# A change to a kernel

A Trainium2 kernel in raw Bass. Each change is traced through the code before it is run; then its result is given, and at the end why.

## The reference

~~~python
import numpy as np
import jax
import jax.numpy as jnp
def _softmax(x, axis=-1):
    return jax.nn.softmax(x, axis=axis)
def _gelu(x):
    return jax.nn.gelu(x, approximate=True)
def _silu(x):
    return jax.nn.silu(x)
def _sigmoid(x):
    return jax.nn.sigmoid(x)
def _layernorm(x, axis=-1, eps=1e-05):
    m = jnp.mean(x, axis=axis, keepdims=True)
    v = jnp.var(x, axis=axis, keepdims=True)
    return (x - m) / jnp.sqrt(v + eps)
def _scatter_add(tgt, idx, src, axis=0):
    return tgt.at[idx].add(src)
def _segment_sum(src, seg, n):
    return jax.ops.segment_sum(src, seg, n)
kernel_name = 'mk_cond_resid_d1_seqx_r4_102d6b'
def setup_inputs(seed: int=0):
    np.random.seed(seed)
    _w = jnp.asarray
    def _rec_inputs():
        import jax
        import jax.numpy as jnp
        _rk = jax.random.key(seed)
        x = -7.109e-05 + 0.9999 * jax.random.normal(jax.random.fold_in(_rk, 1), (64, 64, 512), jnp.float32)
        _lenS = 64 - jax.random.randint(jax.random.fold_in(_rk, 7), (64,), 0, max(1, 64 // 4) + 1, jnp.int32)
        _lenS2 = 64 - jax.random.randint(jax.random.fold_in(_rk, 8), (64,), 0, max(1, 64 // 4) + 1, jnp.int32)
        itok_B_1_198 = jax.random.randint(jax.random.fold_in(_rk, 11), (64,), 1, 199, jnp.int32)
        return (x, itok_B_1_198)
    x, itok_B_1_198 = _rec_inputs()
    def _L0_cond_setup():
        import jax, jax.numpy as jnp
        import numpy as np
        B, C, T = (128, 64, 512)
        S, D = (200, 64)
        key = jax.random.key(seed)
        k1, k2, k3 = jax.random.split(key, 3)
        x = jax.random.normal(k1, (B, C, T), dtype=jnp.float32)
        conditions = jax.random.randint(k2, (B,), 0, S, dtype=jnp.int64)
        weights = jax.random.normal(k3, (S, C, D), dtype=jnp.float32) / jnp.sqrt(jnp.float32(C))
        return {'x': x, 'conditions': conditions, 'weights': weights}
    _L0_cond_all = _L0_cond_setup()
    _L0_cond_in = {k: v for k, v in _L0_cond_all.items() if k in ('weights',)}
    del _L0_cond_all
    return {'x': x, 'itok_B_1_198': itok_B_1_198, 'L0_cond_weights': _L0_cond_in['weights']}
def reference(x, itok_B_1_198, L0_cond_weights):
    import jax
    import jax.numpy as jnp
    def _L0_cond_ref(x, conditions, weights):
        import jax, jax.numpy as jnp
        import numpy as np
        B, C, T = (128, 64, 512)
        S, D = (200, 64)
        w = weights[conditions]
        return jnp.einsum('bct,bcd->bdt', x, w)
    x = x + _L0_cond_ref(x, itok_B_1_198, L0_cond_weights)
    return x
_drawn_inputs = setup_inputs
def setup_inputs(seed=0):
    import zlib
    import numpy as np
    out = dict(_drawn_inputs(seed))
    spreads = {}
    factors = {}
    for name, (base, spread) in spreads.items():
        noise = np.random.default_rng([zlib.crc32(name.encode()), seed]).standard_normal(out[name].shape)
        drawn = base * np.exp(spread * noise) if base else spread * noise
        out[name] = jnp.asarray(drawn.astype(out[name].dtype))
    for name, factor in factors.items():
        out[name] = (out[name] * factor).astype(out[name].dtype)
    return out
~~~

## The kernel

This version passes the check below.

~~~python
import concourse.bass as bass
from concourse import mybir
from contextlib import ExitStack
PAIR = 2
def conditioned_residual_kernel(nc: bass.Bass, x: bass.AP, conditions: bass.AP, table: bass.AP, out: bass.AP):
    fp32 = mybir.dt.float32
    i32 = mybir.dt.int32
    ALU = mybir.AluOpType
    P, PAIRS, T = x.shape
    C = D = P // PAIR
    Q = 32
    K = C // Q
    TURNS = PAIRS // 4
    SETS = 2
    LAST = TURNS - 1
    TILED = TURNS // 2
    ctx = ExitStack()
    with ctx:
        def sbuf(name, shape, dtype):
            return ctx.enter_context(nc.sbuf_tensor(name, shape, dtype))
        def semaphore(name):
            return ctx.enter_context(nc.semaphore(name))
        x_sb = sbuf("x_sb", [P, PAIRS, T], fp32)
        y_sb = sbuf("y_sb", [P, PAIRS, T], fp32)
        condition = sbuf("condition", [1, PAIR, Q], i32)
        row_along = sbuf("row_along", [1, PAIR, K, Q], fp32)
        one = sbuf("one", [1, 1], fp32)
        piece = sbuf("piece", [P, K], fp32)
        table_row = sbuf("table_row", [P, 1], i32)
        gathered = sbuf("gathered", [P, D * Q], fp32)
        w_all = sbuf("w_all", [P, D, PAIRS], fp32)
        w_diag = sbuf("w_diag", [P, PAIRS - 4 * TILED, PAIR * D], fp32)
        product = [[ctx.enter_context(nc.psum_tensor(f"product{s}_{h}", [P, 2, T], fp32)) for h in range(PAIR)]
                   for s in range(SETS)]
        x_loaded = [semaphore(f"x_loaded{turn}") for turn in range(TURNS)]
        condition_loaded = semaphore("condition_loaded")
        one_set = semaphore("one_set")
        rows_along = semaphore("rows_along")
        rows_spread = semaphore("rows_spread")
        pieces_set = semaphore("pieces_set")
        rows_known = semaphore("rows_known")
        w_gathered = semaphore("w_gathered")
        identity_added = semaphore("identity_added")
        w_ready = semaphore("w_ready")
        w_zeroed = semaphore("w_zeroed")
        w_placed = semaphore("w_placed")
        multiplied = semaphore("multiplied")
        moved_by_act = semaphore("moved_by_act")
        moved_by_dve = semaphore("moved_by_dve")
        stored = semaphore("stored")
        def halves(h):
            return slice(h * C, (h + 1) * C)
        def pairs_of(turn):
            return slice(4 * turn, 4 * turn + 4)
        def round_of(turn, j):
            return slice(4 * turn + 2 * j, 4 * turn + 2 * j + 2)
        def transfers(sp):
            for turn in range(TURNS):
                sp.dma_start(x_sb[:, pairs_of(turn), :], x[:, pairs_of(turn), :]).then_inc(x_loaded[turn], 16)
            for turn in range(LAST):
                sp.wait_ge(moved_by_act, turn + 1)
                sp.wait_ge(moved_by_dve, turn + 1)
                sp.dma_start(out[:, pairs_of(turn), :], y_sb[:, pairs_of(turn), :]).then_inc(stored, 16)
            for j in range(2):
                sp.wait_ge(moved_by_act, TURNS + j)
                sp.wait_ge(moved_by_dve, TURNS + j)
                sp.dma_start(out[:, round_of(LAST, j), :], y_sb[:, round_of(LAST, j), :]).then_inc(stored, 16)
            sp.wait_ge(stored, 16 * (TURNS + 1))
        def on_act(act):
            act.dma_start(condition[:, :, :], conditions).then_inc(condition_loaded, 16)
            for turn in range(TURNS):
                if turn < TILED:
                    later = slice(4 * turn, 4 * turn + 4)
                    act.wait_ge(w_ready, 1)
                    for h in range(PAIR):
                        nc.scalar.copy(w_diag[halves(h), later, h * D:(h + 1) * D],
                                       w_all[halves(h), :, pairs_of(TILED + turn)].rearrange("p d n -> p n d")
                                       ).then_inc(w_placed, 1)
                if turn < LAST:
                    act.wait_ge(multiplied, turn + 1)
                    nc.scalar.copy(y_sb[:, 4 * turn:4 * turn + 2, :], product[turn % SETS][0][:, :, :]
                                   ).then_inc(moved_by_act, 1)
            for j in range(2):
                act.wait_ge(multiplied, TURNS + j)
                nc.scalar.copy(y_sb[:, 4 * LAST + 2 * j, :], product[LAST % SETS][j][:, 0, :]).then_inc(moved_by_act, 1)
        def on_pool(pool):
            for q in range(P // Q):
                nc.gpsimd.memset(piece[q * Q:(q + 1) * Q, 0:1], float(1 - q % K)).then_inc(pieces_set, 1)
            pool.wait_ge(pieces_set, 2 * (P // Q))
            nc.gpsimd.memset(w_diag[halves(1), :, 0:D], 0.0).then_inc(w_zeroed, 1)
            pool.wait_ge(rows_known, 1)
            nc.gpsimd.indirect_dma_start(gathered[:, :], None, table,
                                         bass.IndirectOffsetOnAxis(ap=table_row[:, 0:1], axis=0)
                                         ).then_inc(w_gathered, 16)
        def on_pe(pe):
            pe.wait_ge(one_set, 1)
            pe.wait_ge(rows_along, K)
            nc.tensor.matmul(product[0][0][:, 0, 0:1], row_along[:, :, :, :].rearrange("one h k n -> one (h k n)"),
                             one[:, :], start=True, stop=True).then_inc(rows_spread, 1)
            pe.wait_ge(w_ready, 1)
            for turn in range(TURNS):
                pe.wait_ge(x_loaded[turn], 16)
                if turn >= SETS:
                    pe.wait_ge(moved_by_act, turn - SETS + 1)
                    pe.wait_ge(moved_by_dve, turn - SETS + 1)
                if turn == TILED:
                    pe.wait_ge(w_zeroed, 2)
                if turn >= TILED:
                    pe.wait_ge(w_placed, PAIR * (turn - TILED + 1))
                for j in range(2):
                    for g in range(2):
                        n = 4 * turn + 2 * j + g
                        if turn >= TILED:
                            product_of = nc.tensor.matmul(product[turn % SETS][j][:, g, :], w_diag[:, n - 4 * TILED, :],
                                                          x_sb[:, n, :], start=True, stop=True)
                            continue
                        for h in range(PAIR):
                            product_of = nc.tensor.matmul(product[turn % SETS][h][halves(g), j, :],
                                                          w_all[halves(h), :, n], x_sb[halves(h), n, :],
                                                          start=True, stop=True)
                    if turn == LAST or j == 1:
                        product_of.then_inc(multiplied, 1)
        def on_dve(dve):
            nc.vector.memset(w_diag[halves(0), :, D:PAIR * D], 0.0).then_inc(w_zeroed, 1)
            nc.vector.memset(one[:, :], 1.0).then_inc(one_set, 1)
            for q in range(P // Q):
                nc.vector.memset(piece[q * Q:(q + 1) * Q, 1:2], float(q % K)).then_inc(pieces_set, 1)
            dve.wait_ge(condition_loaded, 16)
            for k in range(K):
                nc.vector.tensor_scalar(row_along[:, :, k, :], condition[:, :, :], float(K), float(k), ALU.mult, ALU.add
                                        ).then_inc(rows_along, 1)
            dve.wait_ge(rows_spread, 1)
            nc.vector.tensor_copy(table_row[:, :], product[0][0][:, 0, 0:1]).then_inc(rows_known, 1)
            dve.wait_ge(w_gathered, 16)
            diagonal = bass.AP(gathered, 0, [[D * Q, P], [Q + 1, Q], [Q * Q, K]])
            nc.vector.tensor_tensor(diagonal, diagonal, piece[:, :].unsqueeze(1).to_broadcast([P, Q, K]), ALU.add
                                    ).then_inc(identity_added, 1)
            dve.wait_ge(identity_added, 1)
            nc.vector.transpose(w_all[:, :, :], gathered[:, :].rearrange("p (d c) -> p d c", d=D)
                                ).then_inc(w_ready, 1)
            for turn in range(LAST):
                dve.wait_ge(multiplied, turn + 1)
                nc.vector.tensor_copy(y_sb[:, 4 * turn + 2:4 * turn + 4, :], product[turn % SETS][1][:, :, :]
                                      ).then_inc(moved_by_dve, 1)
            for j in range(2):
                dve.wait_ge(multiplied, TURNS + j)
                nc.vector.tensor_copy(y_sb[:, 4 * LAST + 2 * j + 1, :], product[LAST % SETS][j][:, 1, :]
                                      ).then_inc(moved_by_dve, 1)
        transfers(nc.sync)
        on_act(nc.scalar)
        on_pool(nc.gpsimd)
        on_pe(nc.tensor)
        on_dve(nc.vector)
def kernel(x, itok_B_1_198, L0_cond_weights):
    import numpy as np
    import concourse.bacc as bacc
    from concourse.bass_utils import run_bass_kernel_spmd
    nc = bacc.Bacc("TRN2", target_bir_lowering=False, num_devices=1)
    B, C, T = x.shape
    S, _, D = L0_cond_weights.shape
    Q = 32
    x_laid = np.asarray(x).reshape(B // PAIR, PAIR, C, T).transpose(1, 2, 0, 3).reshape(PAIR * C, B // PAIR, T)
    table = np.asarray(L0_cond_weights).reshape(S, C // Q, Q, D).transpose(0, 1, 3, 2).reshape(S * (C // Q), D * Q)
    arrays = {"x": np.ascontiguousarray(x_laid),
              "conditions": np.ascontiguousarray(np.asarray(itok_B_1_198).reshape(1, B // PAIR, PAIR).transpose(0, 2, 1)),
              "weights": np.ascontiguousarray(table)}
    args = [nc.dram_tensor(name, a.shape, mybir.dt.from_np(a.dtype), kind="ExternalInput").ap()
            for name, a in arrays.items()]
    out = nc.dram_tensor("out", x_laid.shape, mybir.dt.float32, kind="ExternalOutput").ap()
    conditioned_residual_kernel(nc, *args, out)
    result = run_bass_kernel_spmd(nc, [arrays], core_ids=[0])
    laid = np.asarray(result.results[0]["out"])
    tiled = laid[:, :B // 4].reshape(2, D, B // 16, PAIR, 2, T).transpose(2, 4, 0, 3, 1, 5).reshape(B // 2, D, T)
    whole = laid[:, B // 4:].reshape(PAIR, D, B // 4, T).transpose(2, 0, 1, 3).reshape(B // 2, D, T)
    return np.concatenate([tiled, whole])
~~~

## The check

Each version is built for the chip and then run in the instruction-level simulator with its race detector on. The run must end, and the outputs must be finite and agree with the reference within bounds. A version can fail by a data race, a semaphore race, a deadlock, NaN or inf, wrong values, a read of memory that it has not written, or a refusal by the build. The simulator fills memory that was never written with NaN and refuses most reads of bytes that still belong to an earlier tile. The race detector takes semaphore waits and drains, with what follows from them, as order. Queue order serves between TensorE's matmuls and transposes, except in the row-tile case below; on another engine it does not order a compute instruction's write after an earlier compute instruction's read, whatever the distance. It also counts as data races, when nothing orders them, two engines on one PSUM bank and 32-partition quadrant, reads included; two matmuls from different row tiles of one tiling mode into one bank and quadrant; and two Pool instructions in which different Q7 cores both read or both write the same 16 partitions, the cores being counted from each operand's start partition. A wait on an engine's compute instruction covers its earlier compute instructions. Most reads of SBUF or PSUM bytes last written under another tensor's name are refused, padding included.

## Change 1, to the kernel above

~~~diff
--- before.py
+++ after.py
@@ -25,6 +25,7 @@
         condition = sbuf("condition", [1, PAIR, Q], i32)
         row_along = sbuf("row_along", [1, PAIR, K, Q], fp32)
         one = sbuf("one", [1, 1], fp32)
+        zero = sbuf("zero", [P, 1], fp32)
         piece = sbuf("piece", [P, K], fp32)
         table_row = sbuf("table_row", [P, 1], i32)
         gathered = sbuf("gathered", [P, D * Q], fp32)
@@ -35,6 +36,7 @@
         x_loaded = [semaphore(f"x_loaded{turn}") for turn in range(TURNS)]
         condition_loaded = semaphore("condition_loaded")
         one_set = semaphore("one_set")
+        zero_set = semaphore("zero_set")
         rows_along = semaphore("rows_along")
         rows_spread = semaphore("rows_spread")
         pieces_set = semaphore("pieces_set")
@@ -43,7 +45,8 @@
         identity_added = semaphore("identity_added")
         w_ready = semaphore("w_ready")
         w_zeroed = semaphore("w_zeroed")
-        w_placed = semaphore("w_placed")
+        w_placed_by_act = semaphore("w_placed_by_act")
+        w_placed_by_dve = semaphore("w_placed_by_dve")
         multiplied = semaphore("multiplied")
         moved_by_act = semaphore("moved_by_act")
         moved_by_dve = semaphore("moved_by_dve")
@@ -54,7 +57,7 @@
             return slice(4 * turn, 4 * turn + 4)
         def round_of(turn, j):
             return slice(4 * turn + 2 * j, 4 * turn + 2 * j + 2)
-        def transfers(sp):
+        def on_sync(sp):
             for turn in range(TURNS):
                 sp.dma_start(x_sb[:, pairs_of(turn), :], x[:, pairs_of(turn), :]).then_inc(x_loaded[turn], 16)
             for turn in range(LAST):
@@ -66,16 +69,19 @@
                 sp.wait_ge(moved_by_dve, TURNS + j)
                 sp.dma_start(out[:, round_of(LAST, j), :], y_sb[:, round_of(LAST, j), :]).then_inc(stored, 16)
             sp.wait_ge(stored, 16 * (TURNS + 1))
-        def on_act(act):
+        def on_scalar(act):
             act.dma_start(condition[:, :, :], conditions).then_inc(condition_loaded, 16)
+            act.wait_ge(zero_set, 1)
+            for h in range(PAIR):
+                nc.scalar.copy(w_diag[halves(h), :, (1 - h) * D:(2 - h) * D],
+                               zero[halves(h), :].unsqueeze(2).to_broadcast([C, PAIRS - 4 * TILED, D])
+                               ).then_inc(w_zeroed, 1)
+            act.wait_ge(w_ready, 1)
             for turn in range(TURNS):
                 if turn < TILED:
-                    later = slice(4 * turn, 4 * turn + 4)
-                    act.wait_ge(w_ready, 1)
-                    for h in range(PAIR):
-                        nc.scalar.copy(w_diag[halves(h), later, h * D:(h + 1) * D],
-                                       w_all[halves(h), :, pairs_of(TILED + turn)].rearrange("p d n -> p n d")
-                                       ).then_inc(w_placed, 1)
+                    nc.scalar.copy(w_diag[halves(0), pairs_of(turn), 0:D],
+                                   w_all[halves(0), :, pairs_of(TILED + turn)].rearrange("p d n -> p n d")
+                                   ).then_inc(w_placed_by_act, 1)
                 if turn < LAST:
                     act.wait_ge(multiplied, turn + 1)
                     nc.scalar.copy(y_sb[:, 4 * turn:4 * turn + 2, :], product[turn % SETS][0][:, :, :]
@@ -83,16 +89,14 @@
             for j in range(2):
                 act.wait_ge(multiplied, TURNS + j)
                 nc.scalar.copy(y_sb[:, 4 * LAST + 2 * j, :], product[LAST % SETS][j][:, 0, :]).then_inc(moved_by_act, 1)
-        def on_pool(pool):
+        def on_gpsimd(pool):
             for q in range(P // Q):
                 nc.gpsimd.memset(piece[q * Q:(q + 1) * Q, 0:1], float(1 - q % K)).then_inc(pieces_set, 1)
-            pool.wait_ge(pieces_set, 2 * (P // Q))
-            nc.gpsimd.memset(w_diag[halves(1), :, 0:D], 0.0).then_inc(w_zeroed, 1)
             pool.wait_ge(rows_known, 1)
             nc.gpsimd.indirect_dma_start(gathered[:, :], None, table,
                                          bass.IndirectOffsetOnAxis(ap=table_row[:, 0:1], axis=0)
                                          ).then_inc(w_gathered, 16)
-        def on_pe(pe):
+        def on_tensor(pe):
             pe.wait_ge(one_set, 1)
             pe.wait_ge(rows_along, K)
             nc.tensor.matmul(product[0][0][:, 0, 0:1], row_along[:, :, :, :].rearrange("one h k n -> one (h k n)"),
@@ -106,7 +110,8 @@
                 if turn == TILED:
                     pe.wait_ge(w_zeroed, 2)
                 if turn >= TILED:
-                    pe.wait_ge(w_placed, PAIR * (turn - TILED + 1))
+                    pe.wait_ge(w_placed_by_act, turn - TILED + 1)
+                    pe.wait_ge(w_placed_by_dve, turn - TILED + 1)
                 for j in range(2):
                     for g in range(2):
                         n = 4 * turn + 2 * j + g
@@ -120,8 +125,8 @@
                                                           start=True, stop=True)
                     if turn == LAST or j == 1:
                         product_of.then_inc(multiplied, 1)
-        def on_dve(dve):
-            nc.vector.memset(w_diag[halves(0), :, D:PAIR * D], 0.0).then_inc(w_zeroed, 1)
+        def on_vector(dve):
+            nc.vector.memset(zero[:, :], 0.0).then_inc(zero_set, 1)
             nc.vector.memset(one[:, :], 1.0).then_inc(one_set, 1)
             for q in range(P // Q):
                 nc.vector.memset(piece[q * Q:(q + 1) * Q, 1:2], float(q % K)).then_inc(pieces_set, 1)
@@ -131,6 +136,7 @@
                                         ).then_inc(rows_along, 1)
             dve.wait_ge(rows_spread, 1)
             nc.vector.tensor_copy(table_row[:, :], product[0][0][:, 0, 0:1]).then_inc(rows_known, 1)
+            dve.wait_ge(pieces_set, 2 * (P // Q))
             dve.wait_ge(w_gathered, 16)
             diagonal = bass.AP(gathered, 0, [[D * Q, P], [Q + 1, Q], [Q * Q, K]])
             nc.vector.tensor_tensor(diagonal, diagonal, piece[:, :].unsqueeze(1).to_broadcast([P, Q, K]), ALU.add
@@ -138,7 +144,12 @@
             dve.wait_ge(identity_added, 1)
             nc.vector.transpose(w_all[:, :, :], gathered[:, :].rearrange("p (d c) -> p d c", d=D)
                                 ).then_inc(w_ready, 1)
+            dve.wait_ge(w_ready, 1)
             for turn in range(LAST):
+                if turn < TILED:
+                    nc.vector.tensor_copy(w_diag[halves(1), pairs_of(turn), D:PAIR * D],
+                                          w_all[halves(1), :, pairs_of(TILED + turn)].rearrange("p d n -> p n d")
+                                          ).then_inc(w_placed_by_dve, 1)
                 dve.wait_ge(multiplied, turn + 1)
                 nc.vector.tensor_copy(y_sb[:, 4 * turn + 2:4 * turn + 4, :], product[turn % SETS][1][:, :, :]
                                       ).then_inc(moved_by_dve, 1)
@@ -146,11 +157,11 @@
                 dve.wait_ge(multiplied, TURNS + j)
                 nc.vector.tensor_copy(y_sb[:, 4 * LAST + 2 * j + 1, :], product[LAST % SETS][j][:, 1, :]
                                       ).then_inc(moved_by_dve, 1)
-        transfers(nc.sync)
-        on_act(nc.scalar)
-        on_pool(nc.gpsimd)
-        on_pe(nc.tensor)
-        on_dve(nc.vector)
+        on_sync(nc.sync)
+        on_scalar(nc.scalar)
+        on_gpsimd(nc.gpsimd)
+        on_tensor(nc.tensor)
+        on_vector(nc.vector)
 def kernel(x, itok_B_1_198, L0_cond_weights):
     import numpy as np
     import concourse.bacc as bacc
~~~

### Trace

1. The diff, hunk by hunk.
- `zero` [P, 1] fp32 is a new SBUF tensor, 4 bytes a partition.
- `zero_set` is a new semaphore, and `w_placed` splits into `w_placed_by_act` and `w_placed_by_dve`.
- The engine functions are renamed, and so are their five calls.
- ScalarE gains a wait on `zero_set` and two copies of `zero` into the off-diagonal blocks of `w_diag`. Its `w_ready` wait moves before the loop, and it places only half 0.
- GpSimd loses `pool.wait_ge(pieces_set, 8)` and its `w_diag` memset.
- TensorE waits on both placement semaphores, each at `turn - TILED + 1`.
- VectorE sets `zero` instead of a `w_diag` block. It gains waits on `pieces_set` and `w_ready`, and places half 1 in turns 0 to 3.

2. Constants. x is [64, 64, 512], laid as [128, 32, 512]. So P=128, PAIRS=32, T=512, C=D=64, Q=32, K=2, TURNS=8, LAST=7, TILED=4. `w_diag` is [128, 16, 128]. Each `product` tensor is 2*512*4 = 4096 bytes, two banks, and four of them fill eight banks. SBUF growth is one tiny tensor beside two of 64 KiB and three of 8 KiB, far from the limit.

3. Is the zero operand well formed? `zero[halves(h), :]` is [64, 1], and `.unsqueeze(2)` gives [64, 1, 1]. `to_broadcast([C, PAIRS - 4 * TILED, D])` asks for [64, 16, 64], and both free dims have size 1, so both can take step 0. The output `w_diag[halves(h), :, (1 - h) * D:(2 - h) * D]` is [64, 16, 64] with steps 128 and 1. Input and output start at partition 0 for h=0 and 64 for h=1. Dim 0 steps one row in each, which is what the Trainium skill's SBUF page asks of an engine operand. Fp32 SBUF to SBUF is legal for ScalarE. The shapes match.

4. Is `zero` written before it is read? VectorE's first instruction is `nc.vector.memset(zero[:, :], 0.0).then_inc(zero_set, 1)` over all 128 partitions, and ScalarE runs `act.wait_ge(zero_set, 1)` before both copies. The increment is on the memset itself, so it marks completion.

5. Does `w_diag` get all its bytes, each once?
- h=0 zero: partitions 0-63, columns 64-127.
- h=1 zero: partitions 64-127, columns 0-63.
- ScalarE placement: partitions 0-63, columns 0-63, slots 4t to 4t+3 for t=0..3.
- VectorE placement: partitions 64-127, columns 64-127, the same slots.
The four blocks tile [128, 16, 128] exactly, with no overlap. No two engines write the same bytes, and no same-engine pair overlaps.

6. Is the placement source right? At turn t both read `pairs_of(TILED + turn)`: t=0 reads pairs 16-19 into slots 0-3, t=1 reads 20-23 into 4-7, t=3 reads 28-31 into 12-15. The matmul for n uses `w_diag[:, n - 4 * TILED, :]`, slot n-16. n=16 is slot 0, n=31 is slot 15. The rearranged input is [64, 4, 64], as is each output. VectorE's output `D:PAIR * D` is columns 64-127. Values agree with a block-diagonal weight.

7. Are the reads of `w_all` ordered after the transpose? ScalarE has `act.wait_ge(w_ready, 1)` once, ahead of every placement. On VectorE the reader follows the transpose on its own queue, where the Trainium skill's VectorE page says the DRAIN does not make a read after a write safe. The new `dve.wait_ge(w_ready, 1)` stands between `nc.vector.transpose` and the first copy, so that pair is ordered. `w_all` is never rewritten, so no write has to follow these reads.

8. Does TensorE wait for enough? At turn 4 it needs `w_zeroed` 2; ScalarE's two copies are its only increments. It then needs `w_placed_by_act` 1 and `w_placed_by_dve` 1. At turn 5 both are 2, at turn 7 both are 4. ScalarE increments for turns 0-3, four in all. VectorE's `range(LAST)` is 0..6 with `if turn < TILED`, so also four. Each semaphore has one incrementing engine, so value k means placements 0 to k-1. The old single semaphore counted 2 a turn from ScalarE alone.

9. The removed GpSimd wait. What did `pool.wait_ge(pieces_set, 2 * (P // Q))` carry? First, it kept the `w_diag` memset, starting at partition 64, clear of the `piece` memsets on other Q7 cores; that memset is gone. Second, it ordered Pool's writes of `piece[:, 0:1]` before the gather and hence before VectorE's add. Does the add still see them? `dve.wait_ge(pieces_set, 2 * (P // Q))` is now on VectorE, value 8. Increments are 4 from Pool and 4 from VectorE, 8 in total, so no subset meets it. It covers both columns, VectorE's own memsets included. The remaining Pool memsets start at 0, 32, 64 and 96 and touch disjoint partitions.

10. The gather. `table_row` is written by VectorE with `rows_known`, and Pool waits on it before `indirect_dma_start`. The add waits `w_gathered` 16. `gathered` is then changed in place and waited through `identity_added` before the transpose. Both add inputs start at partition 0, so the quadrant hang does not apply. The following placements have one tensor input each, so none is an instruction with two SBUF inputs in different quadrants.

11. Is there a wait cycle? ScalarE issues the conditions DMA before blocking on `zero_set`, which VectorE raises first. Its two zero copies need nothing else. Then `w_ready` depends on `condition_loaded`, `rows_along`, the spreading matmul, `rows_known`, the gather and Pool's memsets; none waits on ScalarE beyond the issued DMA. Turn 0: both movers place, then wait for `multiplied` 1, while TensorE needs only `w_ready` and `x_loaded[0]`. Turn 2 needs `moved_by_*` 1. Turn 4 needs `moved_by_*` 3 and placement 1, which turn 0 gave before its move. Turn 7 needs moved 6 and placement 4, raised in turn 3. All can be met.

12. PSUM. The early `product[0][0][:, 0, 0:1]` is read by VectorE before the transpose, and TensorE rewrites it after `w_ready`, which covers that read. In turns 0-6 ScalarE reads `product[s][0]` and VectorE `product[s][1]`, disjoint banks. In turn 7 they read bank 0 and bank 1 of tensor j, while TensorE works on the other j. Row tiles h=0 and h=1 write separate tensors. At turn 4 full-array matmuls reuse set 0 after both moves of turn 2. The new copies touch no PSUM.

13. Stores. `moved_by_act` and `moved_by_dve` still reach 7 from turns 0-6 and 9 at the end; SP waits 1..7, then 8 and 9, and `stored` reaches 16*9. The placements use separate semaphores, so these counts are undisturbed. The renamed definitions each have a matching call.

14. Weighing. No fault was met. The riskiest new access is VectorE's placement reading `w_all` right behind its own transpose, closed by `dve.wait_ge(w_ready, 1)`; next is the read of `piece` after Pool's wait was dropped, closed by VectorE's wait for 8. The small remaining doubt is the double broadcast of `zero` in the builder. The forecast is a pass.

Verdict before the run: it passes the check (chance of passing: 94 in 100).

### Result

The version passed the check. It also gave the right result on a Trainium2 chip.

## Why change 1 passed

A near version failed with a data race:

~~~text
RaceCondition: Single-core race (core 0)
READ(piece) without proper synchronization with prior op WRITE(piece) which is Pool instruction #5, but this READ is only synchronized with Pool instructions through #4.
Prior Instruction I-112 :  PL Memset out=[dt.float32@piece_set:[[2, 32], [1, 1]]] mode=Const constant=1065353216  update:S[pieces_set]++1
Current Instruction I-213 : DVE TensorTensor wait:S[w_gathered]>=16 out=[dt.float32@gathered_set:[[2048, 128], [33, 32], [1024, 2]]] in=[dt.float32@gathered_set:[[2048, 128], [33, 32], [1024, 2]], dt.float32@piece_set:[[2, 128], [0, 32], [1, 2]]] op=AluOpType.add  update:S[identity_added]++1
~~~

From that version to this one:

~~~diff
--- before.py
+++ after.py
@@ -137,4 +137,5 @@
             dve.wait_ge(rows_spread, 1)
             nc.vector.tensor_copy(table_row[:, :], product[0][0][:, 0, 0:1]).then_inc(rows_known, 1)
+            dve.wait_ge(pieces_set, 2 * (P // Q))
             dve.wait_ge(w_gathered, 16)
             diagonal = bass.AP(gathered, 0, [[D * Q, P], [Q + 1, Q], [Q * Q, K]])
~~~

The easiest place to break was the read of `piece` by VectorE's in-place add. Pool writes `piece[:, 0:1]`. In the kernel before the change, `pool.wait_ge(pieces_set, 2 * (P // Q))` stood before `indirect_dma_start`, so those writes were ordered before the gather, and `w_gathered` carried that order to VectorE. The change removes this wait together with Pool's `w_diag` memset. It adds the same count on the reader: `dve.wait_ge(pieces_set, 2 * (P // Q))`. Four increments from Pool and four from VectorE make 8, so all of them must have arrived.

The near version lacks only that line. Its message names I-112, a Pool Memset with constant 1065353216 (1.0 as fp32, so q = 0 or q = 2), and I-213, the VectorE TensorTensor that waits on `w_gathered` alone. The read is ordered only through Pool instruction #4, and the write is #5. The deciding rule comes from the message: the gather's completion does not cover a Pool memset issued before it that Pool has neither waited for nor drained. The Trainium skill's GPSIMD page agrees that a Pool instruction's completion gates whatever waits on its semaphore and does not hold back the next Pool instruction.

The other new reader, the `w_all` placement right behind VectorE's own transpose, is ordered by `dve.wait_ge(w_ready, 1)`. Removing that wait was not run.

The trace in hindsight. The forecast was right. Step 9 decided it: it took the removed Pool wait apart, found that it also ordered `piece` before the add, and found the VectorE wait for 4 + 4 = 8 that replaces it. That is the pair the near version's message names. Step 7 closed the other new dependence, on `w_all`. The passing build settles step 14's doubt about the double broadcast of `zero`.

Step 14 ranked the `w_all` read as riskier than `piece`. The near run shows the `piece` wait is required, and tells nothing of the other.

To carry over. When a wait is removed from an engine that also issues a DMA, list every earlier write that the wait ordered for readers of that DMA's semaphore, and check that each reader is still ordered after those writes, here by its own wait, since the DMA's completion does not cover earlier memsets that the engine has neither waited for nor drained.
